# Key-sum of the linear attention: vector-engine running total, one closing set of matmuls, and the reuse of the bias buffer for it

A Trainium2 kernel in raw Bass, reviewed for correctness before it was run.

## The reference

~~~python
import numpy as np
import jax
import jax.numpy as jnp
def _softmax(x, axis=-1):
    return jax.nn.softmax(x, axis=axis)
def _gelu(x):
    return jax.nn.gelu(x, approximate=True)
def _silu(x):
    return jax.nn.silu(x)
def _sigmoid(x):
    return jax.nn.sigmoid(x)
def _layernorm(x, axis=-1, eps=1e-05):
    m = jnp.mean(x, axis=axis, keepdims=True)
    v = jnp.var(x, axis=axis, keepdims=True)
    return (x - m) / jnp.sqrt(v + eps)
def _scatter_add(tgt, idx, src, axis=0):
    return tgt.at[idx].add(src)
def _segment_sum(src, seg, n):
    return jax.ops.segment_sum(src, seg, n)
kernel_name = 'mk_gps_d1_gnn_r8_2c2934'
def setup_inputs(seed: int=0):
    np.random.seed(seed)
    _w = jnp.asarray
    def _rec_inputs():
        import jax
        import jax.numpy as jnp
        _gk = jax.random.key(seed)
        x = -6.415e-05 + 1 * jax.random.normal(jax.random.fold_in(_gk, 1), (1250, 1024), jnp.float32)
        src = jax.random.randint(jax.random.fold_in(_gk, 2), (40000,), 0, 1250, jnp.int32)
        dst = jax.random.randint(jax.random.fold_in(_gk, 3), (40000,), 0, 1250, jnp.int32)
        _o = jnp.argsort(dst, stable=True)
        src = src[_o]
        dst = dst[_o]
        edge_type_8 = jax.random.randint(jax.random.fold_in(_gk, 12), (40000,), 0, 8, jnp.int32)
        return (x, src, dst, edge_type_8)
    x, src, dst, edge_type_8 = _rec_inputs()
    def _L0_gnn_setup():
        import jax, jax.numpy as jnp
        import numpy as np
        N, D, R, E = (1250, 1024, 8, 10000)
        def _rgcn(x, edge_index, edge_type, weight, root, bias):
            src, dst = (edge_index[0], edge_index[1])
            msgs = x[src]
            out = x @ root + bias
            n = x.shape[0]
            for r in range(weight.shape[0]):
                mask = (edge_type == r).astype(x.dtype)
                sums = jax.ops.segment_sum(msgs * mask[:, None], dst, num_segments=n)
                cnt = jax.ops.segment_sum(mask, dst, num_segments=n)
                mean = sums / jnp.maximum(cnt, 1.0)[:, None]
                out = out + mean @ weight[r]
            return out
        key = jax.random.key(seed)
        ks = jax.random.split(key, 8)
        s = 1.0 / np.sqrt(D)
        x = jax.random.normal(ks[0], (N, D), dtype=jnp.float32)
        edge_index = jax.random.randint(ks[1], (2, E), 0, N, dtype=jnp.int64)
        edge_type = jax.random.randint(ks[2], (E,), 0, R, dtype=jnp.int64)
        weight = jax.random.normal(ks[3], (R, D, D), dtype=jnp.float32) * s
        root = jax.random.normal(ks[4], (D, D), dtype=jnp.float32) * s
        bias = jnp.zeros((D,), dtype=jnp.float32)
        w_gate = jax.random.normal(ks[5], (2 * D, D), dtype=jnp.float32) * (1.0 / np.sqrt(2 * D))
        b_gate = jnp.zeros((D,), dtype=jnp.float32)
        return {'x': x, 'edge_index': edge_index, 'edge_type': edge_type, 'weight': weight, 'root': root, 'bias': bias, 'w_gate': w_gate, 'b_gate': b_gate}
    _L0_gnn_all = _L0_gnn_setup()
    _L0_gnn_in = {k: v for k, v in _L0_gnn_all.items() if k in ('weight', 'root', 'bias', 'w_gate', 'b_gate')}
    del _L0_gnn_all
    def _L0_mix_setup():
        import jax, jax.numpy as jnp
        import numpy as np
        DIM = 1024
        HEADS = 16
        DIM_HEAD = 64
        SCALE = DIM_HEAD ** (-0.5)
        def _split_heads(t):
            b, n, _ = t.shape
            return t.reshape(b, n, HEADS, DIM_HEAD).transpose(0, 2, 1, 3)
        key = jax.random.key(seed)
        ks = jax.random.split(key, 7)
        init = lambda k, shape: jax.random.normal(k, shape, dtype=jnp.float32) * shape[0] ** (-0.5)
        return {'x': jax.random.normal(ks[0], (4, 512, DIM), dtype=jnp.float32), 'Wq': init(ks[1], (DIM, HEADS * DIM_HEAD)), 'Wk': init(ks[2], (DIM, HEADS * DIM_HEAD)), 'Wv': init(ks[3], (DIM, HEADS * DIM_HEAD)), 'Wg': init(ks[4], (DIM, HEADS * DIM_HEAD)), 'bg': jnp.zeros((HEADS * DIM_HEAD,), dtype=jnp.float32), 'Wo': init(ks[5], (HEADS * DIM_HEAD, DIM))}
    _L0_mix_all = _L0_mix_setup()
    _L0_mix_in = {k: v for k, v in _L0_mix_all.items() if k in ('Wq', 'Wk', 'Wv', 'Wg', 'bg', 'Wo')}
    del _L0_mix_all
    def _L0_ffn_setup():
        import jax, jax.numpy as jnp
        import numpy as np
        SEQ, BATCH, D_IN, D_LAT = (512, 64, 1024, 1024)
        key = jax.random.key(seed)
        ks = jax.random.split(key, 5)
        scale = 0.02
        d_cat = D_IN + D_LAT
        return {'x': jax.random.normal(ks[0], (SEQ, BATCH, D_IN), dtype=jnp.float32), 'W_f': jax.random.normal(ks[1], (D_LAT, d_cat), dtype=jnp.float32) * scale, 'b_f': jnp.zeros((D_LAT,), dtype=jnp.float32), 'W_i': jax.random.normal(ks[2], (D_LAT, d_cat), dtype=jnp.float32) * scale, 'b_i': jnp.zeros((D_LAT,), dtype=jnp.float32), 'W_o': jax.random.normal(ks[3], (D_LAT, d_cat), dtype=jnp.float32) * scale, 'b_o': jnp.zeros((D_LAT,), dtype=jnp.float32), 'W_c': jax.random.normal(ks[4], (D_LAT, d_cat), dtype=jnp.float32) * scale, 'b_c': jnp.zeros((D_LAT,), dtype=jnp.float32)}
    _L0_ffn_all = _L0_ffn_setup()
    _L0_ffn_in = {k: v for k, v in _L0_ffn_all.items() if k in ('W_f', 'b_f', 'W_i', 'b_i', 'W_o', 'b_o', 'W_c', 'b_c')}
    del _L0_ffn_all
    return {'x': x, 'src': src, 'dst': dst, 'edge_type_8': edge_type_8, 'L0_gnn_weight': _L0_gnn_in['weight'], 'L0_gnn_root': _L0_gnn_in['root'], 'L0_gnn_bias': _L0_gnn_in['bias'], 'L0_gnn_w_gate': _L0_gnn_in['w_gate'], 'L0_gnn_b_gate': _L0_gnn_in['b_gate'], 'L0_mix_Wq': _L0_mix_in['Wq'], 'L0_mix_Wk': _L0_mix_in['Wk'], 'L0_mix_Wv': _L0_mix_in['Wv'], 'L0_mix_Wg': _L0_mix_in['Wg'], 'L0_mix_bg': _L0_mix_in['bg'], 'L0_mix_Wo': _L0_mix_in['Wo'], 'L0_ffn_W_f': _L0_ffn_in['W_f'], 'L0_ffn_b_f': _L0_ffn_in['b_f'], 'L0_ffn_W_i': _L0_ffn_in['W_i'], 'L0_ffn_b_i': _L0_ffn_in['b_i'], 'L0_ffn_W_o': _L0_ffn_in['W_o'], 'L0_ffn_b_o': _L0_ffn_in['b_o'], 'L0_ffn_W_c': _L0_ffn_in['W_c'], 'L0_ffn_b_c': _L0_ffn_in['b_c']}
def reference(x, src, dst, edge_type_8, L0_gnn_weight, L0_gnn_root, L0_gnn_bias, L0_gnn_w_gate, L0_gnn_b_gate, L0_mix_Wq, L0_mix_Wk, L0_mix_Wv, L0_mix_Wg, L0_mix_bg, L0_mix_Wo, L0_ffn_W_f, L0_ffn_b_f, L0_ffn_W_i, L0_ffn_b_i, L0_ffn_W_o, L0_ffn_b_o, L0_ffn_W_c, L0_ffn_b_c):
    import jax
    import jax.numpy as jnp
    def _L0_gnn_ref(x, edge_index, edge_type, weight, root, bias, w_gate, b_gate):
        import jax, jax.numpy as jnp
        import numpy as np
        N, D, R, E = (1250, 1024, 8, 10000)
        def _rgcn(x, edge_index, edge_type, weight, root, bias):
            src, dst = (edge_index[0], edge_index[1])
            msgs = x[src]
            out = x @ root + bias
            n = x.shape[0]
            for r in range(weight.shape[0]):
                mask = (edge_type == r).astype(x.dtype)
                sums = jax.ops.segment_sum(msgs * mask[:, None], dst, num_segments=n)
                cnt = jax.ops.segment_sum(mask, dst, num_segments=n)
                mean = sums / jnp.maximum(cnt, 1.0)[:, None]
                out = out + mean @ weight[r]
            return out
        u = _rgcn(x, edge_index, edge_type, weight, root, bias)
        z = jnp.concatenate([u, x], axis=1) @ w_gate + b_gate
        h = jnp.tanh(u) * z + x * (1.0 - z)
        return h
    def _L0_mix_ref(x, Wq, Wk, Wv, Wg, bg, Wo):
        import jax, jax.numpy as jnp
        import numpy as np
        DIM = 1024
        HEADS = 16
        DIM_HEAD = 64
        SCALE = DIM_HEAD ** (-0.5)
        def _split_heads(t):
            b, n, _ = t.shape
            return t.reshape(b, n, HEADS, DIM_HEAD).transpose(0, 2, 1, 3)
        q = _split_heads(x @ Wq)
        k = _split_heads(x @ Wk)
        v = _split_heads(x @ Wv)
        g = _split_heads(x @ Wg + bg)
        q = jax.nn.elu(q) + 1.0
        k = jax.nn.elu(k) + 1.0
        g = jax.nn.sigmoid(g)
        kv = jnp.einsum('bhnd,bhne->bhde', k, v)
        k_sum = k.sum(axis=-2)
        z = 1.0 / jnp.clip(jnp.einsum('bhnd,bhd->bhn', q, k_sum), 1e-06)
        out = jnp.einsum('bhnd,bhde->bhne', q * SCALE, kv)
        out = out * z[..., None] * g
        b, h, n, d = out.shape
        out = out.transpose(0, 2, 1, 3).reshape(b, n, h * d)
        return out @ Wo
    def _L0_ffn_ref(x, W_f, b_f, W_i, b_i, W_o, b_o, W_c, b_c):
        import jax, jax.numpy as jnp
        import numpy as np
        SEQ, BATCH, D_IN, D_LAT = (512, 64, 1024, 1024)
        d_lat = W_f.shape[0]
        W_all = jnp.concatenate([W_f, W_i, W_o, W_c], axis=0)
        b_all = jnp.concatenate([b_f, b_i, b_o, b_c], axis=0)
        batch = x.shape[1]
        h0 = jnp.zeros((batch, d_lat), dtype=x.dtype)
        c0 = jnp.zeros((batch, d_lat), dtype=x.dtype)
        def step(carry, x_t):
            h, c = carry
            z = jnp.concatenate([h, x_t], axis=-1)
            gates = z @ W_all.T + b_all
            f_t = jax.nn.sigmoid(gates[:, 0 * d_lat:1 * d_lat])
            i_t = jax.nn.sigmoid(gates[:, 1 * d_lat:2 * d_lat])
            o_t = jax.nn.sigmoid(gates[:, 2 * d_lat:3 * d_lat])
            g_t = jnp.tanh(gates[:, 3 * d_lat:4 * d_lat])
            c_t = f_t * c + i_t * g_t
            h_t = o_t * jnp.tanh(c_t)
            return ((h_t, c_t), h_t)
        _, hidden_states = jax.lax.scan(step, (h0, c0), x)
        return hidden_states
    edge_index = jnp.stack([src, dst])
    xn = _layernorm(x, axis=-1)
    x = x + _L0_gnn_ref(xn, edge_index, edge_type_8, L0_gnn_weight, L0_gnn_root, L0_gnn_bias, L0_gnn_w_gate, L0_gnn_b_gate) + _L0_mix_ref(xn[None], L0_mix_Wq, L0_mix_Wk, L0_mix_Wv, L0_mix_Wg, L0_mix_bg, L0_mix_Wo)[0]
    x = x + _L0_ffn_ref(_layernorm(x, axis=-1)[None], L0_ffn_W_f, L0_ffn_b_f, L0_ffn_W_i, L0_ffn_b_i, L0_ffn_W_o, L0_ffn_b_o, L0_ffn_W_c, L0_ffn_b_c)[0]
    return x
_drawn_inputs = setup_inputs
def setup_inputs(seed=0):
    import zlib
    import numpy as np
    out = dict(_drawn_inputs(seed))
    spreads = {'L0_gnn_bias': (0.0, 0.1),
     'L0_gnn_b_gate': (0.0, 0.1),
     'L0_mix_bg': (0.0, 2.0),
     'L0_ffn_b_f': (0.0, 0.1),
     'L0_ffn_b_i': (0.0, 2.0),
     'L0_ffn_b_o': (0.0, 2.0),
     'L0_ffn_b_c': (0.0, 0.8)}
    factors = {'L0_mix_Wq': 26.677,
     'L0_mix_Wk': 8.0,
     'L0_mix_Wv': 8.0,
     'L0_mix_Wg': 8.0,
     'L0_mix_Wo': 8.0,
     'L0_ffn_W_i': 4.693,
     'L0_ffn_W_o': 4.389}
    for name, (base, spread) in spreads.items():
        noise = np.random.default_rng([zlib.crc32(name.encode()), seed]).standard_normal(out[name].shape)
        drawn = base * np.exp(spread * noise) if base else spread * noise
        out[name] = jnp.asarray(drawn.astype(out[name].dtype))
    for name, factor in factors.items():
        out[name] = (out[name] * factor).astype(out[name].dtype)
    return out
~~~

## The kernel before

This version passed the check below.

Parts that the change does not touch are left out, as marked.

~~~python
from contextlib import ExitStack
import concourse.bass as bass
from concourse import mybir
F32 = mybir.dt.float32
F32R = mybir.dt.float32r
BF16 = mybir.dt.bfloat16
I16 = mybir.dt.int16
I32 = mybir.dt.int32
ALU = mybir.AluOpType
ACT = mybir.ActivationFunctionType
AX = mybir.AxisListType
N = 1250
D = 1024
E = 40000
R = 8
T = 10
P = N // T
K = D // 128
H = 512
HEAD = 64
PAIRS = D // (2 * HEAD)
EC = E // P
B = R * T
CAP = 5
SLOTS = CAP * 128
MAX_ROUNDS = -(-E // SLOTS)
SORTED = E + (MAX_ROUNDS + 1) * SLOTS
KEY = 128
NO_ROW = 4096
LN_EPS = 1e-5
CB = 8
COUNTS = EC // CB
V_, G_, ROOT_, GATEX_, K_, Q_, O_ = range(7)
STAGES_A = 7
STORED = 4
INPUT_, CELL_, OUTPUT_ = range(3)
STAGES_E = 3
CONSTS = 3
TILE_IN = 32
KV_COPIES = 4
# ... lines 41 to 44 left out
OFFSETS_AT = (ROOT_, 2)
PLACES = 12
# ... lines 47 to 72 left out
def build(nc, x, src, dst, edge_type, weight, root, bias, w_gate, b_gate, Wq, Wk, Wv, Wg, bg, Wo,
          W_i, b_i, W_o, b_o, W_c, b_c, out):
    with ExitStack() as ctx:
        def sem(name):
            return ctx.enter_context(nc.semaphore(name))
        def dram(name, shape, dt=F32):
            return nc.dram_tensor(name, shape, dt).ap()
# ... lines 80 to 91 left out
        top = [up(nc.sbuf_base)]
        def at(offset, name, shape, dt=F32):
            return nc.alloc_sbuf_tensor_at(name, shape, dt, offset=offset)
        def put(name, shape, dt=F32):
            size = {F32: 4, F32R: 4, I32: 4, BF16: 2}[dt]
            for n in shape[1:]:
                size *= n
            a = at(top[0], name, shape, dt)
            top[0] += up(size)
            return a
        ident = put("ident", [128, 128])
        iota = put("iota", [128, P])
        meta = put("meta", [128, B + 8], I32)
        inv = put("inv", [128, B])
        ksum = put("ksum", [128, PAIRS, 2])
        stats = put("stats", [128, 16])
        den = put("den", [128, 16])
        ones2 = put("ones2", [128, 2])
        idx = put("idx", [128, 2, 8], I32)
        bias_at = top[0]
        bias_sb = put("bias_sb", [128, D])
        pay_at = top[0]
        pay = put("pay", [128, EC, 2], I32)
        pos = put("pos", [128, EC], I32)
        Whi = put("Whi", [128, K, D], F32R)
        Wlo = put("Wlo", [128, K, D], F32R)
        Wraw = put("Wraw", [128, K, D])
        free = top[0]
        aThi = put("aThi", [128, T, K, P], F32R)
        aTlo = put("aTlo", [128, T, K, P], F32R)
        io_at = top[0]
        io = put("io", [128, 2, D])
        res = put("res", [128, 2, D])
        small_at = top[0]
        kv = at(small_at, "kv", [128, PAIRS, 128])
        qT = at(small_at + 4096, "qT", [128, K, P])
        raw_edges = at(free + (T - 1) * K * P * 4, "raw_edges", [128, 3, EC], I32)
        top[0] = small_at
        bucket = put("bucket", [128, EC])
        node = put("node", [128, EC])
        cum = put("cum", [128, B + 1])
        per = put("per", [128, B])
        off = put("off", [128, B])
# ... lines 135 to 137 left out
        scan = put("scan", [128, 2, EC])
        sel = at(pay_at + EC * 8, "sel", [128, EC])
        oh_node = at(step_at, "oh_node", [128, CB, P], BF16)
        oh_bucket = at(step_at + up(CB * P * 2), "oh_bucket", [128, CB, B], BF16)
        assert top[0] <= small_at + 8096 and step_at + up(CB * P * 2) + CB * B * 2 <= small_at + 8096
        top[0] = free
# ... lines 144 to 147 left out
        OH = put("OH", [128, 2, CAP, P], F32R)
        Ghi = put("Ghi", [128, 2, D], F32R)
        Glo = put("Glo", [128, 2, D], F32R)
        U = put("U", [128, T, D])
        assert top[0] <= nc.sbuf_usable_end
        keybase = at(bias_at + B * CAP * 8, "keybase", [128, B])
        pay_all = at(bias_at, "pay_all", [128, B, CAP, 2], I32)
        idx_all = at(pay_at, "idx_all", [128, B, CAP], I32)
        loc_all = at(pay_at + up(B * CAP * 4), "loc_all", [128, B, CAP])
        assert 2 * up(B * CAP * 4) <= EC * 12
        uThi = at(free, "uThi", [128, 2, K, P], F32R)
        uTlo = at(free + up(8 * K * P), "uTlo", [128, 2, K, P], F32R)
        th_at = free + 2 * up(8 * K * P)
        th = at(th_at, "th", [128, 2, D])
        tile_at = (th_at + 8 * D, free + up(4 * T * K * P) + up(4 * K * P))
        ld = [at(tile_at[i], f"ld{i}", [128, 3, D]) for i in range(2)]
        assert tile_at[0] + 12 * D <= free + up(4 * T * K * P) and tile_at[1] + 12 * D <= top[0] - 4 * T * D
        x1s = at(small_at, "x1s", [128, 2, D])
        ones = at(io_at, "ones", [128, P])
        before = at(io_at + 512, "before", [128, P])
        place = at(io_at + 1024, "place", [128, 2, EC])
        nobody = at(io_at + 1024 + 8 * EC, "nobody", [128, 2 * (SORTED - E) // 128], I32)
        acc = ctx.enter_context(nc.psum_tensor("acc", [128, 2, 2, H], F32))
        tp = ctx.enter_context(nc.psum_tensor("tp", [128, 2, H], F32))
        aux = ctx.enter_context(nc.psum_tensor("aux", [128, 2, H], F32))
        tpv = tp[:, :, 0:4 * P]
        turned_weight = (aux, tp)
        degrees = aux[0:P, 1, 256:256 + B]
        def as_blocks(a):
            return a.rearrange("p (h b) n -> p h (b n)", h=2)
        w_raw = [sem(f"w_raw{k}") for k in range(K)]
        w_hi, w_lo = sem("w_hi"), sem("w_lo")
        kstep = sem("kstep")
        x_in = [sem(f"x_in{i}") for i in range(2)]
        ln_done, xn_st = sem("ln_done"), [sem(f"xn_st{i}") for i in range(2)]
        turned, at_hi, at_lo = sem("turned"), sem("at_hi"), sem("at_lo")
        bias_in = sem("bias_in")
        evac = sem("evac")
        sig = sem("sig")
        res_st = [sem(f"res_st{i}") for i in range(2)]
        acc_st = [sem(f"acc_st{i}") for i in range(2)]
        neg, expd = sem("neg"), sem("expd")
        kv_done, kv_sb = sem("kv_done"), sem("kv_sb")
        q_turned, q_T, num_done, num_out, o_turned, ot_hi, ot_lo = (
            sem(n) for n in ("q_turned", "q_T", "num_done", "num_out", "o_turned", "ot_hi", "ot_lo"))
        const, edges_in, sent = sem("const"), sem("edges_in"), sem("sent")
        edges_made = sem("edges_made")
        dve_step, pool_step = sem("dve_step"), sem("pool_step")
        passed_dve, passed_pool = sem("passed_dve"), sem("passed_pool")
        sort_cum, sort_sum, sort_off, pos_done, scattered = (
            sem(n) for n in ("sort_cum", "sort_sum", "sort_off", "pos_done", "scattered"))
        cnt_oh, cnt_mm, inv_done, meta_done = (
            sem(n) for n in ("cnt_oh", "cnt_mm", "inv_done", "meta_done"))
        pay_in, tables = sem("pay_in"), sem("tables")
        u_in = sem("u_in")
        idx_ready, oh_ready = sem("idx_ready"), sem("oh_ready")
        raw_in = [sem(f"raw_in{c}") for c in range(CAP)]
        g_zero, g_hi, g_lo, agg = sem("g_zero"), sem("g_hi"), sem("g_lo"), sem("agg")
        mean_out, m_turned, mt_hi, mt_lo, acc_free = (
            sem(n) for n in ("mean_out", "m_turned", "mt_hi", "mt_lo", "acc_free"))
        kv_zero, sort_const, keybase_done, table_step = (
            sem(n) for n in ("kv_zero", "sort_const", "keybase_done", "table_step"))
        less_xn = sem("less_xn")
        b_out = sem("b_out")
# ... lines 212 to 223 left out
        A_TILES = STAGES_A * T
# ... lines 225 to 229 left out
        LO_CREDIT, AGG_CREDIT, ACC_CREDIT = CAP, 2, 2
# ... lines 231 to 235 left out
        def _(sp):
# ... lines 237 to 246 left out
            def store_tile(s, t):
                if s == G_:
                    sp.wait_ge(sig, t + 1)
                else:
                    sp.wait_ge(evac, s * T + t + 1)
                move_tile(sp, scratch_a[s][rows(t), :], res[0:P, t % 2, :], res_st[t % 2])
            load_io(0, x)
# ... lines 254 to 257 left out
            for s in range(STAGES_A):
                if s in biases_a:
                    if s > G_:
                        sp.wait_ge(evac, s * T)
                    load_bias(biases_a[s])
                if s > V_:
                    load_w(s + 1, weights_a[s + 1] if s + 1 < STAGES_A else weight[0])
                if s == Q_:
                    for t in range(2):
                        sp.wait_ge(kv_done, T - 1 + t)
                        load_io(t, g_d)
                if s == O_:
# ... lines 270 to 272 left out
                for t in range(T):
# ... lines 274 to 293 left out
                    if s == K_ and t >= 1 and t + 1 < T:
                        sp.wait_ge(kv_done, t)
                        load_io(t + 1, v_d)
                    if s == Q_ and t >= 1 and t + 1 < T:
                        sp.wait_ge(num_out, t)
                        load_io(t + 1, g_d)
                    if s == O_ and t >= 1 and t + 1 < T:
                        sp.wait_ge(evac, s * T + t)
                        load_io(t + 1, x)
                if s == STORED - 1:
                    for i in range(2):
                        sp.wait_ge(res_st[i], TILE_IN * STORED * (T // 2))
                        sp.wait_ge(xn_st[i], TILE_IN * (T // 2))
            def load_sums(first, last):
# ... lines 308 to 310 left out
            load_sums(0, 3)
            sp.wait_ge(evac, A_TILES)
            sp.wait_ge(kstep, A_TILES * K)
            sp.wait_ge(acc_st[0], TILE_IN * (T // 2))
# ... lines 315 to 367 left out
            for s in range(STAGES_E):
# ... lines 369 to 372 left out
                for t in range(T):
# ... lines 374 to 391 left out
                    sp.wait_ge(made_e[s], t + 1)
                    move_tile(sp, (gi_d, tc_d, out)[s][rows(t), :], res[0:P, t % 2, :], e_st[t % 2])
            for i in range(2):
                sp.wait_ge(e_st[i], TILE_IN * STAGES_E * (T // 2))
                sp.wait_ge(xn_st[i], TILE_IN * (T // 2))
                sp.wait_ge(x1_st[i], TILE_IN * (T // 2))
                sp.wait_ge(acc_st[i], TILE_IN * (T // 2))
        @block.tensor
        def _(pe):
            def split_product(slot, lhs_hi, lhs_lo, k, signal=kstep):
                first, last = k == 0, k == K - 1
                for a, w, start, stop in ((lhs_hi, Whi, first, False), (lhs_hi, Wlo, False, False),
                                          (lhs_lo, Whi, False, last)):
                    for h in range(2):
                        mm = nc.tensor.matmul(acc[0:P, slot, h, :], a, w[:, k, h * H:(h + 1) * H],
                                              start=start, stop=stop)
                mm.then_inc(signal, 1)
            def turn(source):
                for k in range(K):
                    tr = nc.tensor.transpose(tp[:, k // 4, (k % 4) * P:(k % 4 + 1) * P],
                                             source[:, k * 128:(k + 1) * 128], ident[0:P, 0:P])
                return tr
            def turn_x(t):
                pe.wait_ge(ln_done, t + 1)
                if t:
                    pe.wait_ge(at_lo, t)
                turn(io[0:P, t % 2, :]).then_inc(turned, 1)
            def kv_tile(t):
                pe.wait_ge(evac, K_ * T + t + 1)
                pe.wait_ge(x_in[t % 2], io_count(K_, t))
                for h in range(PAIRS):
                    cols = slice(h * 128, (h + 1) * 128)
                    nc.tensor.matmul(tp[:, h // 4, (h % 4) * 128:(h % 4 + 1) * 128], res[0:P, t % 2, cols],
                                     io[0:P, t % 2, cols], start=(t == 0 and h % 4 == 0), stop=(t == T - 1),
                                     skip_group_check=True)
                    mm = nc.tensor.matmul(aux[:, 0, 2 * h:2 * h + 2], res[0:P, t % 2, cols], ones2[0:P, :],
                                          start=(t == 0 and h == 0), stop=(t == T - 1), skip_group_check=True)
                mm.then_inc(kv_done, 1)
            def turn_q(t):
                pe.wait_ge(evac, Q_ * T + t + 1)
                if t == 0:
                    pe.wait_ge(kv_sb, KV_COPIES)
                else:
                    pe.wait_ge(ot_lo, t)
                turn(res[0:P, t % 2, :]).then_inc(q_turned, 1)
            def numerator(t):
                pe.wait_ge(q_T, t + 1)
                if t:
                    pe.wait_ge(num_out, t)
                for h in range(PAIRS):
                    nc.tensor.matmul(acc[0:P, t % 2, h // 4, (h % 4) * 128:(h % 4 + 1) * 128], qT[:, h, :],
                                     kv[:, h, :], start=True, stop=True)
                    mm = nc.tensor.matmul(aux[0:P, 1, 2 * h:2 * h + 2], qT[:, h, :], ksum[:, h, :],
                                          start=True, stop=True)
                mm.then_inc(num_done, 1)
            def turn_o(t):
                pe.wait_ge(num_out, t + 1)
                pe.wait_ge(q_T, t + 1)
                turn(res[0:P, t % 2, :]).then_inc(o_turned, 1)
            def sort_sums():
                pe.wait_ge(sort_cum, 1)
                pe.wait_ge(sort_const, 3)
                nc.tensor.matmul(aux[0:P, 1, 0:B], ones[0:P, :], per[0:P, :], start=True, stop=True)
                nc.tensor.matmul(aux[0:P, 1, 128:128 + B], before[0:P, :], per[0:P, :],
                                 start=True, stop=True).then_inc(sort_sum, 1)
            def count_step(n):
                pe.wait_ge(cnt_oh, 2 * (n + 1))
                for j in range(CB):
                    mm = nc.tensor.matmul(degrees, oh_node[0:P, j, :], oh_bucket[0:P, j, :],
                                          start=(n == 0 and j == 0), stop=(n == COUNTS - 1 and j == CB - 1))
                mm.then_inc(cnt_mm, 1)
            def sums(i, slot, blocks):
                for c in blocks:
# ... lines 465 to 472 left out
                    for part, start, stop in ((Ghi, c == 0, False), (Glo, False, c == CAP - 1)):
                        for h in range(2):
                            mm = nc.tensor.matmul(aux[0:P, h, :], OH[:, slot, c, :],
                                                  part[:, g, h * H:(h + 1) * H], start=start, stop=stop)
                    mm.then_inc(agg, 1)
            def turn_mean(i):
                pe.wait_ge(mean_out, i + 1)
# ... lines 480 to 509 left out
            def tile_a(s, t):
# ... lines 511 to 515 left out
                elif q >= 2:
                    pe.wait_ge(evac, q - 1)
                if s == V_:
                    pe.wait_ge(at_lo, t + 1)
# ... lines 520 to 536 left out
            def bucket_step(i, slot, weight_count, last=False):
                for k in range(K):
# ... lines 539 to 544 left out
                    split_product(slot, mThi[:, slot, k, :], mTlo[:, slot, k, :], k)
            pe.wait_ge(evac, A_TILES)
            with pe.Fori(0, rounds) as rnd:
                i0 = rnd * B
# ... lines 549 to 569 left out
            def turn_weight(s, k):
# ... lines 571 to 573 left out
                if k == 1:
                    pe.wait_ge(et_lo, 1 if s == 1 else T)
                if (s - 1) * K + k >= 2:
                    pe.wait_ge(w2_lo, K * s + k - 1)
# ... lines 578 to 581 left out
            def turn_x1(t):
# ... lines 583 to 587 left out
                if t == 1:
                    pe.wait_ge(w2_lo, 2 * K)
                turn(io[0:P, t % 2, :]).then_inc(x1_turned, 1)
            turn_u(0)
            for t in range(T):
# ... lines 593 to 623 left out
        def _(act):
# ... lines 625 to 655 left out
            def turned_means(i, slot):
                act.wait_ge(m_turned, i + 1)
                act.wait_ge(kstep, A_TILES * K if is_first(i) else i * K + (A_TILES - 1) * K)
                nc.scalar.copy(as_blocks(mThi[:, slot, :, :]), tpv).then_inc(mt_hi, 1)
            def split_relation(stage, blocks):
# ... lines 661 to 702 left out
            for s in range(STAGES_A):
                for t in range(T):
# ... lines 705 to 730 left out
                    if s == V_:
# ... lines 732 to 734 left out
                        nc.scalar.copy(res[0:P, t % 2, :], acc[0:P, t % 2, :, :].rearrange("p h n -> p (h n)")
                                       ).then_inc(evac, 1)
                    if s == G_:
                        act.wait_ge(evac, s * T + t + 1)
                        nc.scalar.activation(res[0:P, t % 2, :], res[0:P, t % 2, :], ACT.Sigmoid).then_inc(sig, 1)
                    if s in (K_, Q_):
                        act.wait_ge(neg, (s - K_) * T + t + 1)
                        nc.scalar.activation(res[0:P, t % 2, :], res[0:P, t % 2, :], ACT.Exp).then_inc(expd, 1)
                    if s == O_:
                        act.wait_ge(evac, s * T + t + 1)
                        move_tile(act, acc_d[rows(t), :], res[0:P, t % 2, :], acc_st[t % 2])
            act.wait_ge(meta_done, 2)
# ... lines 747 to 786 left out
            for s in range(STAGES_E):
                for t in range(T):
# ... lines 789 to 793 left out
                    f = ACT.Tanh if s == CELL_ else ACT.Sigmoid
                    nc.scalar.activation(res[0:P, t % 2, :], res[0:P, t % 2, :], f).then_inc(e_act, 1)
                    if s == CELL_:
                        act.wait_ge(cell, t + 1)
                        nc.scalar.activation(res[0:P, t % 2, :], res[0:P, t % 2, :], ACT.Tanh).then_inc(cell_th, 1)
        @block.vector
        def _(dve):
# ... lines 801 to 825 left out
            def ln_x(t):
                dve.wait_ge(x_in[t % 2], io_count(V_, t))
                layer_norm(io[0:P, t % 2, :]).then_inc(ln_done, 1)
            def lo_of_turned(out_hi, out_lo, hi, count, done):
                dve.wait_ge(hi, count)
# ... lines 831 to 838 left out
            def sort_offsets():
# ... lines 840 to 847 left out
                chain(nc.vector.tensor_scalar(stats[0:P, 15:16], stats[0:P, 15:16], float(SLOTS - 1),
                                              1.0 / SLOTS, ALU.add, ALU.mult))
                nc.vector.tensor_scalar(meta[0:P, B:B + 1], stats[0:P, 15:16], -0.4995, None,
                                        ALU.add).then_inc(meta_done, 1)
            def place_buckets(first, count):
                def offsets(b):
# ... lines 854 to 856 left out
                for b in range(first, first + count):
                    if b + 1 < first + count:
                        step.inc(offsets(b + 1))
                    chain(nc.vector.tensor_tensor(sel[0:P, :], sel[0:P, :], place[0:P, b % 2, :], ALU.add))
                if first + count == B:
                    nc.vector.tensor_copy(pos[0:P, :], sel[0:P, :]).then_inc(pos_done, 1)
            def count_step(n):
                if n:
                    dve.wait_ge(cnt_mm, n)
                for out_oh, value, width in ((oh_node, node, P), (oh_bucket, bucket, B)):
                    nc.vector.tensor_tensor(
                        out_oh[0:P, :, :], value[0:P, n * CB:(n + 1) * CB].unsqueeze(2).to_broadcast([P, CB, width]),
                        iota[0:P, 0:width].unsqueeze(1).to_broadcast([P, CB, width]), ALU.is_equal).then_inc(cnt_oh, 1)
            def in_degrees():
                dve.wait_ge(cnt_mm, COUNTS)
                nc.vector.tensor_scalar(inv[0:P, :], degrees, 1.0, None, ALU.max).then_inc(inv_done, 1)
                dve.wait_ge(inv_done, 1)
                nc.vector.reciprocal(inv[0:P, :], inv[0:P, :]).then_inc(inv_done, 1)
            def product(slot):
                return acc[0:P, slot, :, :].rearrange("p h n -> p (h n)")
            def elu_plus_one(s, t):
                n = (s - K_) * T + t
                dve.wait_ge(kstep, K * (s * T + t + 1))
                nc.vector.tensor_scalar(res[0:P, t % 2, :], product(t % 2), 0.0, None, ALU.min).then_inc(neg, 1)
                dve.wait_ge(expd, n + 1)
                nc.vector.scalar_tensor_tensor(res[0:P, t % 2, :], product(t % 2), 0.0, res[0:P, t % 2, :],
                                               ALU.max, ALU.add).then_inc(evac, 1)
            def kv_to_sbuf():
                dve.wait_ge(kv_done, T)
                both = tp[:, :, :].rearrange("p h (b n) -> p (h b) n", n=128)
                for h in range(2):
                    part, cols = slice(h * HEAD, (h + 1) * HEAD), slice(h * HEAD, (h + 1) * HEAD)
                    nc.vector.tensor_copy(kv[part, :, cols], both[part, :, cols]).then_inc(kv_sb, 1)
                    nc.vector.tensor_copy(ksum[part, :, h], aux[part, 0, h:2 * PAIRS:2]).then_inc(kv_sb, 1)
            def attend(t):
                dve.wait_ge(num_done, t + 1)
                chain(nc.vector.tensor_scalar(den[0:P, :], aux[0:P, 1, 0:2 * PAIRS], 1e-6, None, ALU.max))
                chain(nc.vector.reciprocal(den[0:P, :], den[0:P, :]))
                heads = res[0:P, t % 2, :].rearrange("p (h e) -> p h e", e=HEAD)
                chain(nc.vector.scalar_tensor_tensor(
                    heads, product(t % 2).rearrange("p (h e) -> p h e", e=HEAD), float(HEAD) ** -0.5,
                    den[0:P, :].unsqueeze(2).to_broadcast([P, 2 * PAIRS, HEAD]), ALU.mult, ALU.mult))
                dve.wait_ge(x_in[t % 2], io_count(Q_, t))
                nc.vector.tensor_tensor(res[0:P, t % 2, :], res[0:P, t % 2, :], io[0:P, t % 2, :],
                                        ALU.mult).then_inc(num_out, 1)
            def free_res(s, t):
                q = s * T + t
                if s < STORED:
                    if q >= 2:
                        dve.wait_ge(res_st[t % 2], TILE_IN * (q // 2))
                elif s == K_:
                    if t < 2:
                        dve.wait_ge(res_st[t % 2], TILE_IN * STORED * T // 2)
                    else:
                        dve.wait_ge(kv_done, t - 1)
                elif s == Q_:
                    if t < 2:
                        dve.wait_ge(kv_done, T - 1 + t)
                    else:
                        dve.wait_ge(o_turned, t - 1)
                elif t < 2:
# ... lines 918 to 920 left out
            def finish_tile(s, t):
# ... lines 922 to 926 left out
                if s == O_:
                    dve.wait_ge(x_in[t % 2], io_count(O_, t))
                    nc.vector.tensor_tensor(res[0:P, t % 2, :], product(t % 2), io[0:P, t % 2, :],
                                            ALU.add).then_inc(evac, 1)
                else:
                    dve.wait_ge(bias_in, 16 * s)
                    nc.vector.tensor_tensor(res[0:P, t % 2, :], product(t % 2), bias_sb[0:P, :],
                                            ALU.add).then_inc(evac, 1)
            def tables_of_round(rnd):
                dve.wait_ge(pay_in, (rnd + 1) * (16 * B))
# ... lines 937 to 943 left out
                nc.vector.tensor_tensor(idx_all[:, :, :], idx_all[:, :, :].bitcast(F32), pay_all[:, :, :, 0],
                                        ALU.add).then_inc(tables, 1)
                dve.wait_ge(tables, rnd + 1)
            def edges_of_bucket(i, slot, b, first=False):
# ... lines 948 to 965 left out
            def u_add(i, slot, t):
                dve.wait_ge(kstep, i * K + (A_TILES + 1) * K)
                dve.sem_inc(passed_dve, 1)
                u = U[0:P, bass.ds(t, 1), :].rearrange("p o n -> p (o n)")
                nc.vector.tensor_tensor(u, product(slot), u, ALU.add).then_inc(acc_free, 1)
            def split_relation(stage, blocks):
                for k in blocks:
# ... lines 973 to 1025 left out
            for s in range(STAGES_A):
                for t in range(T):
# ... lines 1028 to 1055 left out
                    if (s, t) == (O_, T - 3):
                        dve.wait_ge(kstep, (O_ * T + 6) * K)
                        dve.sem_inc(g_lo, LO_CREDIT)
                        edges_of_bucket(0, 0, 0, first=True)
                        edges_of_bucket(1, 1, 1, first=True)
                    if (s, t) == (O_, T - 2):
                        lo_part(0, 0, 0)
                        lo_part(0, 0, 1)
                    if (s, t) == (O_, T - 1):
                        lo_part(0, 0, 2)
                        lo_part(0, 0, 3)
                        split_relation(STAGES_A, range(0, 2))
                        lo_part(0, 0, 4)
                        split_relation(STAGES_A, range(2, 4))
                        lo_part(1, 1, 0)
                        lo_part(1, 1, 1)
                        split_relation(STAGES_A, range(4, 6))
                    if s >= Q_ and 2 <= n < T + 2:
                        lo_of_turned(aThi[:, n - 2, :, :], aTlo[:, n - 2, :, :], ot_hi, n - 1, ot_lo)
                    if t == T - 1 and s + 1 < STAGES_A:
                        split_stage(s + 1, range(0, 5))
                    if s >= Q_ and 1 <= n < T + 1:
                        attend(n - 1)
                    if t == T - 1 and s + 1 < STAGES_A:
                        split_stage(s + 1, range(5, 6))
                    if s != V_:
                        finish_tile(s, t)
                    if t == T - 1 and s + 1 < STAGES_A:
                        split_stage(s + 1, range(6, K))
                    if (s, t) == (O_, T - 1):
                        lo_of_means(0, 0)
                        split_relation(STAGES_A, range(6, K))
            dve.wait_ge(meta_done, 2)
            rounds = dve.value_load(meta[0:1, B:B + 1], min_val=1, max_val=MAX_ROUNDS)
            with dve.Fori(0, rounds) as rnd:
                i0 = rnd * B
                stage0 = rnd * R + STAGES_A
                relation_work(i0, 0, stage0, first=True)
                with dve.Fori(1, R - 1) as r:
                    relation_work(i0 + r * T, r * T, stage0 + r)
                relation_work(i0 + (R - 1) * T, (R - 1) * T, stage0 + (R - 1), last=True)
                u_add(i0 + (B - 1), 1, T - 1)
                with dve.If(rnd + 1 < rounds):
                    tables_of_round(rnd + 1)
                    round_start(i0 + B, stage0 + R)
                    dve.sem_inc(passed_dve, 1)
            dve.wait_ge(acc_free, rounds * B + ACC_CREDIT)
            dve.sem_inc(b_out, 1)
            def u_lo(t):
                lo_of_turned(uThi[:, t % 2, :, :], uTlo[:, t % 2, :, :], ut_hi, t + 1, ut_lo)
            def gate(t):
# ... lines 1107 to 1109 left out
                zx, att = ld[s][0:P, 0, :], ld[s][0:P, 2, :]
                nc.vector.tensor_tensor(zx, product(s), zx, ALU.add).then_inc(c_evac, 1)
                dve.wait_ge(less_xn, 2 * (t + 1))
                dve.wait_ge(c_evac, t + 1)
                chain(nc.vector.tensor_tensor(th[0:P, s, :], th[0:P, s, :], zx, ALU.mult))
                nc.vector.tensor_tensor(zx, th[0:P, s, :], att, ALU.add).then_inc(x1_made, 1)
            def ln_x1(t):
                dve.wait_ge(e_in[t % 2], TILE_IN * (t // 2 + 1))
                layer_norm(io[0:P, t % 2, :]).then_inc(ln2_done, 1)
            def x1_lo(t):
                lo_of_turned(aThi[:, t, :, :], aTlo[:, t, :, :], et_hi, t + 1, et_lo)
# ... lines 1121 to 1142 left out
            def finish_gate(s, t):
# ... lines 1144 to 1149 left out
                dve.wait_ge(kstep2, K * (T + q + 1))
                nc.vector.tensor_tensor(a, product(t % 2), bias_sb[0:P, :], ALU.add).then_inc(e_evac, 1)
                if s == INPUT_:
                    return
                dve.wait_ge(e_act, q + 1)
                dve.wait_ge(e_in[t % 2], TILE_IN * (s * (T // 2) + t // 2 + 1))
                if s == CELL_:
                    nc.vector.tensor_tensor(a, a, io[0:P, t % 2, :], ALU.mult).then_inc(cell, 1)
                else:
                    chain(nc.vector.tensor_tensor(a, a, io[0:P, t % 2, :], ALU.mult))
                    dve.wait_ge(x1s_in[t % 2], TILE_IN * (t // 2 + 1))
                    nc.vector.tensor_tensor(a, a, x1s[0:P, t % 2, :], ALU.add).then_inc(out_made, 1)
            for s in range(STAGES_E):
                for t in range(T):
# ... lines 1164 to 1171 left out
        def _(pool):
# ... lines 1173 to 1177 left out
            nc.gpsimd.iota(iota[:, :], pattern=[[1, P]], base=0, channel_multiplier=0,
                           allow_small_or_imprecise_dtypes=True).then_inc(const, 1)
            nc.gpsimd.memset(ones2[:, :], 1.0).then_inc(const, 1)
            step.wait(pool)
            nc.gpsimd.affine_select(out=ident[:, :], in_=ident[:, :], pattern=[[-1, 128]], base=0,
# ... lines 1183 to 1187 left out
            for k in range(2, T):
                chain(nc.gpsimd.tensor_scalar(part[k % 2], node[0:P, :], float(P * k), None, ALU.is_ge))
                step.inc(nc.gpsimd.tensor_tensor(bucket[0:P, :], bucket[0:P, :], part[k % 2], ALU.add))
            step.wait(pool)
            chain(nc.gpsimd.tensor_scalar(part[0], bucket[0:P, :], float(-P), None, ALU.mult))
            step.inc(nc.gpsimd.tensor_tensor(node[0:P, :], node[0:P, :], part[0], ALU.add))
            chain(nc.gpsimd.tensor_copy(part[1], raw_edges[0:P, 2, :]))
            chain(nc.gpsimd.tensor_scalar(part[1], part[1], float(T), None, ALU.mult))
            chain(nc.gpsimd.tensor_tensor(bucket[0:P, :], bucket[0:P, :], part[1], ALU.add))
            step.inc(nc.gpsimd.tensor_copy(pay[0:P, :, 0], raw_edges[0:P, 0, :]))
            chain(nc.gpsimd.tensor_scalar(part[0], bucket[0:P, :], float(KEY), None, ALU.mult))
            chain(nc.gpsimd.tensor_tensor(part[0], part[0], node[0:P, :], ALU.add))
            nc.gpsimd.tensor_copy(pay[0:P, :, 1], part[0]).then_inc(edges_made, 1)
            pool.wait_ge(turned, T)
            for i in range(2):
                pool.wait_ge(xn_st[i], TILE_IN * (T // 2))
            nc.gpsimd.memset(ones[:, :], 1.0).then_inc(sort_const, 1)
            nc.gpsimd.memset(before[:, :], 1.0).then_inc(sort_const, 1)
            step.inc(nc.gpsimd.memset(nobody[:, :], 1 << 20))
            pool.wait_ge(sort_const, 2)
            nc.gpsimd.affine_select(out=before[:, :], in_=before[:, :], pattern=[[1, P]], base=0,
                                    channel_multiplier=-1, compare_op=ALU.is_gt, fill=0.0).then_inc(sort_const, 1)
            step.wait(pool)
            pool.dma_start(sorted_d[E:SORTED, :].rearrange("(p n) c -> p (n c)", p=128),
                           nobody[:, :]).then_inc(sent, 16)
            pool.wait_ge(pos_done, 1)
            for j in range(EC):
                pool.indirect_dma_start(sorted_d, bass.IndirectOffsetOnAxis(ap=pos[0:P, j:j + 1], axis=0),
                                        pay[0:P, j, :], None).then_inc(scattered, 16)
            pool.wait_ge(evac, STORED * T)
            nc.gpsimd.iota(keybase[:, :], pattern=[[KEY, B]], base=0, channel_multiplier=0,
                           allow_small_or_imprecise_dtypes=True).then_inc(keybase_done, 1)
            def load_payloads(rnd):
                with pool.Fori(0, B) as b:
                    first = pool.value_load(meta[0:1, bass.ds(b, 1)], min_val=0, max_val=E) + rnd * SLOTS
                    pool.dma_start(pay_all[:, bass.ds(b, 1), :, :].rearrange("p o c e -> p (o c e)"),
                                   sorted_d[bass.ds(first, SLOTS), :].rearrange("(p c) e -> p (c e)", p=128)
                                   ).then_inc(pay_in, 16)
            pool.wait_ge(scattered, 16 * EC)
            pool.wait_ge(sent, 16)
            pool.wait_ge(meta_done, 2)
            load_payloads(0)
            pool.wait_ge(kstep, (O_ * T + 6) * K)
            nc.gpsimd.memset(Graw[:, :, :], 0.0).then_inc(g_zero, 1)
            pool.wait_ge(g_zero, 1)
            rounds = pool.value_load(meta[0:1, B:B + 1], min_val=1, max_val=MAX_ROUNDS)
            with pool.Fori(0, rounds) as rnd:
                with pool.Fori(0, B // 2) as m:
                    for slot in range(2):
                        i = rnd * B + m * 2 + slot
                        pool.wait_ge(idx_ready, i + 1)
# ... lines 1239 to 1248 left out
            for t in range(T):
                s = t % 2
                xn, att = ld[s][0:P, 1, :], ld[s][0:P, 2, :]
                pool.wait_ge(ld_in[s], 3 * TILE_IN * (t // 2 + 1))
                nc.gpsimd.tensor_tensor(att, att, xn, ALU.add).then_inc(less_xn, 1)
                pool.wait_ge(th_done, t + 1)
                nc.gpsimd.tensor_tensor(th[0:P, s, :], th[0:P, s, :], xn, ALU.subtract).then_inc(less_xn, 1)
def kernel(**inputs):
# ... lines 1257 to 1264 left out
    for name in names:
        a = np.ascontiguousarray(inputs[name])
        arrays[f"in_{name}"] = a
        args.append(nc.dram_tensor(f"in_{name}", a.shape, mybir.dt.from_np(a.dtype), kind="ExternalInput").ap())
    args.append(nc.dram_tensor("out_x", [N, D], F32, kind="ExternalOutput").ap())
# ... lines 1270 to 1273 left out
~~~

## The change

The attention denominator needs the sum of the transformed keys over all nodes. Instead of eight two-column matmuls for each of the ten key tiles, the vector engine adds each finished tile into `k_total`, and the tensor engine reduces that total over partitions once, after the last tile. `k_total` takes the space of `bias_sb`, which no stage needs after `GATEX_` until the rounds are over. The GpSimd engine, which later places `keybase` and the payloads there, now waits for the end of the key-value product.

~~~diff
--- before.py
+++ after.py
@@ -109,8 +109,9 @@
         ones2 = put("ones2", [128, 2])
         idx = put("idx", [128, 2, 8], I32)
         bias_at = top[0]
         bias_sb = put("bias_sb", [128, D])
+        k_total = at(bias_at, "k_total", [128, D])
         pay_at = top[0]
         pay = put("pay", [128, EC, 2], I32)
         pos = put("pos", [128, EC], I32)
         Whi = put("Whi", [128, K, D], F32R)
@@ -186,8 +187,9 @@
         sig = sem("sig")
         res_st = [sem(f"res_st{i}") for i in range(2)]
         acc_st = [sem(f"acc_st{i}") for i in range(2)]
         neg, expd = sem("neg"), sem("expd")
+        k_added = sem("k_added")
         kv_done, kv_sb = sem("kv_done"), sem("kv_sb")
         q_turned, q_T, num_done, num_out, o_turned, ot_hi, ot_lo = (
             sem(n) for n in ("q_turned", "q_T", "num_done", "num_out", "o_turned", "ot_hi", "ot_lo"))
         const, edges_in, sent = sem("const"), sem("edges_in"), sem("sent")
@@ -420,13 +422,16 @@
                 pe.wait_ge(evac, K_ * T + t + 1)
                 pe.wait_ge(x_in[t % 2], io_count(K_, t))
                 for h in range(PAIRS):
                     cols = slice(h * 128, (h + 1) * 128)
-                    nc.tensor.matmul(tp[:, h // 4, (h % 4) * 128:(h % 4 + 1) * 128], res[0:P, t % 2, cols],
-                                     io[0:P, t % 2, cols], start=(t == 0 and h % 4 == 0), stop=(t == T - 1),
-                                     skip_group_check=True)
-                    mm = nc.tensor.matmul(aux[:, 0, 2 * h:2 * h + 2], res[0:P, t % 2, cols], ones2[0:P, :],
-                                          start=(t == 0 and h == 0), stop=(t == T - 1), skip_group_check=True)
+                    mm = nc.tensor.matmul(tp[:, h // 4, (h % 4) * 128:(h % 4 + 1) * 128], res[0:P, t % 2, cols],
+                                          io[0:P, t % 2, cols], start=(t == 0 and h % 4 == 0), stop=(t == T - 1),
+                                          skip_group_check=True)
+                if t == T - 1:
+                    pe.wait_ge(k_added, T)
+                    for h in range(PAIRS):
+                        mm = nc.tensor.matmul(aux[:, 0, 2 * h:2 * h + 2], k_total[0:P, h * 128:(h + 1) * 128],
+                                              ones2[0:P, :], start=True, stop=True)
                 mm.then_inc(kv_done, 1)
             def turn_q(t):
                 pe.wait_ge(evac, Q_ * T + t + 1)
                 if t == 0:
@@ -880,8 +885,16 @@
                 nc.vector.tensor_scalar(res[0:P, t % 2, :], product(t % 2), 0.0, None, ALU.min).then_inc(neg, 1)
                 dve.wait_ge(expd, n + 1)
                 nc.vector.scalar_tensor_tensor(res[0:P, t % 2, :], product(t % 2), 0.0, res[0:P, t % 2, :],
                                                ALU.max, ALU.add).then_inc(evac, 1)
+            def add_up_k(t):
+                dve.wait_ge(evac, K_ * T + t + 1)
+                if t == 0:
+                    nc.vector.tensor_copy(k_total[0:P, :], res[0:P, 0, :]).then_inc(k_added, 1)
+                else:
+                    dve.wait_ge(k_added, t)
+                    nc.vector.tensor_tensor(k_total[0:P, :], k_total[0:P, :], res[0:P, t % 2, :],
+                                            ALU.add).then_inc(k_added, 1)
             def kv_to_sbuf():
                 dve.wait_ge(kv_done, T)
                 both = tp[:, :, :].rearrange("p h (b n) -> p (h b) n", n=128)
                 for h in range(2):
@@ -1079,8 +1092,10 @@
                     if t == T - 1 and s + 1 < STAGES_A:
                         split_stage(s + 1, range(5, 6))
                     if s != V_:
                         finish_tile(s, t)
+                    if s == K_:
+                        add_up_k(t)
                     if t == T - 1 and s + 1 < STAGES_A:
                         split_stage(s + 1, range(6, K))
                     if (s, t) == (O_, T - 1):
                         lo_of_means(0, 0)
@@ -1213,9 +1228,9 @@
             pool.wait_ge(pos_done, 1)
             for j in range(EC):
                 pool.indirect_dma_start(sorted_d, bass.IndirectOffsetOnAxis(ap=pos[0:P, j:j + 1], axis=0),
                                         pay[0:P, j, :], None).then_inc(scattered, 16)
-            pool.wait_ge(evac, STORED * T)
+            pool.wait_ge(kv_done, T)
             nc.gpsimd.iota(keybase[:, :], pattern=[[KEY, B]], base=0, channel_multiplier=0,
                            allow_small_or_imprecise_dtypes=True).then_inc(keybase_done, 1)
             def load_payloads(rnd):
                 with pool.Fori(0, B) as b:
~~~

## The check

The check is the build for the chip, then a run in the instruction-level simulator with its race detector on. The run must end, and the outputs must be finite and agree with the reference within bounds. The ways it can end:

A. it passes
B. a data race: two accesses to the same memory (SBUF, PSUM or DRAM) that nothing orders, a PSUM bank conflict among them
C. a semaphore race: a wait that different increments can meet, or an increment or clear that is not ordered with a wait and can change what the wait sees
D. deadlock or hang: instructions wait on each other for ever, whether the build finds the cycle, the simulator stops, or the run times out
E. NaN or inf turns up in an output or on the way
F. wrong values: finite, but they differ from the reference by more than the check allows
G. a read of memory that was never written or still holds another tile's data, or an access out of bounds
H. the build refuses the kernel: no space, an operand or instruction that the hardware rules do not allow, or a check of the builder such as low-precision accumulation
I. the chip stops the program with an error

## The review, before the run

**The shared SBUF region (riskiest).** `k_total` covers the 4096 bytes per partition at `bias_at`. `bias_sb` holds the same bytes, `pay_all` takes bytes 0 to 3200 (80·5·8), and `keybase` takes 3200 to 3520.

- Before: the last reader of `bias_sb` in this phase is `finish_tile(GATEX_, 9)` on the vector engine, which brings `evac` to 40. The first write of `k_total` follows `dve.wait_ge(evac, K_ * T + t + 1)`, which is 41 at t = 0. The last bias DMA was already awaited through `bias_in`. The K and Q tiles go through `elu_plus_one` and O adds `io`, so no bias is read there.
- After: `keybase` is written behind `pool.wait_ge(kv_done, T)`. The tenth `kv_done` sits on the last `k_total` matmul, behind `pe.wait_ge(k_added, T)` and `evac` 50. That orders all ten additions, all eight PE reads and the old bias reads before the iota. `load_payloads(0)` comes later on the same queue. The old wait, `evac` 40, would have been a race; it was replaced.

**`k_added`.** Only the vector engine increments it, once per K tile, ten in all. Trip t waits for t before the read-modify-write, and t = 0 is a copy, so nothing unwritten is read. PE waits for exactly 10.

**`res` slots.** `add_up_k(t)` is a new reader.
- Its own read follows the `evac` wait for that tile.
- Tile t+2 rewrites the slot after `add_up_k(t+1)` has waited for `k_added` ≥ t+1, so the read is finished.
- Q tile 0 reuses slot 0 after the wait for 9 in `add_up_k(9)`.
- Q tile 1 reuses slot 1 after `kv_done` 10, which implies `k_added` 10.
- PE reads of `res` and `io` are still covered by `kv_done` for every tile. `mm` is now the last `tp` matmul for t < 9 and the last `aux` matmul for t = 9, so the total stays ten.

**PSUM.** The eight outputs are disjoint column pairs of `aux` bank 0. Each has `start=True, stop=True`. A later start clears written-bits over the bank but leaves the earlier columns' data, as the Trainium skill's PSUM page states, and nothing accumulates onto them afterwards. `numerator` already uses this form in bank 1 and is read the same way. `degrees` and the sort sums lie in bank 1, so no open group is cut. Dropping `skip_group_check` is sound because each group closes at once; the `tp` groups keep it. `kv_to_sbuf` reads both buffers after `kv_done` 10.

**Deadlock.** PE's new wait comes after its wait for `evac` 50. On the vector engine `add_up_k(9)` directly follows `finish_tile(K_, 9)`, needs only `evac` 50 and `k_added` 9, and stands before the rest of `split_stage` and before `kv_to_sbuf`. No cycle forms there. GpSimd now resumes slightly later, around the start of Q. It would hang only if the vector engine waited for `keybase_done` or `pay_in` before finishing K. The tables feed `edges_of_bucket(0, 0, 0, first=True)` at (O_, T-3) and need `scattered` and all payload loads, so that wait belongs late. Its exact line is not shown, and this is the place that deserves the least trust.

**Shapes and numerics.** The stationary operand is [125, 128] and `ones2` is [125, 2], giving [128, 2], as before. All is fp32. Adding ten positive tiles first and then reducing over 125 partitions changes only the rounding. Rows above 125 are never read. One more semaphore leaves the visible count, about 80 before the hidden lines, below the 256 on the core, of which some are reserved.

Chances: A 90, B 3, C 1, D 2, E 0.5, F 1.5, G 0.5, H 1, I 0.5.

Forecast: A

## The result

The version passed the check.

## An earlier try

An earlier version of this change failed with a data race:

~~~text
RaceCondition: Single-core race (core 0)
WRITE(k_total_59) without proper synchronization with prior op WRITE(k_total_59) which is DVE instruction #786, but this WRITE is only synchronized with DVE instructions through #785.
Prior Instruction I-12053 : DVE TensorCopy wait:S[evac]>=41 out=[dt.float32@k_total_59_set:[[1024, 125], [1, 1024]]] in=[dt.float32@res_68_set:[[2048, 125], [1, 1024]]]  update:S[k_added]++1
Current Instruction I-12055 : DVE TensorCopy wait:S[evac]>=41 out=[dt.float32@k_total_59_set:[[1024, 125], [1, 1024]]] in=[dt.float32@res_68_set:[[2048, 125], [1, 1024]]]  update:S[k_added]++1
~~~

From that version to this one:

~~~diff
--- before.py
+++ after.py
@@ -1089,20 +1089,18 @@
                         split_stage(s + 1, range(0, 5))
                     if s >= Q_ and 1 <= n < T + 1:
                         attend(n - 1)
                     if t == T - 1 and s + 1 < STAGES_A:
                         split_stage(s + 1, range(5, 6))
                     if s != V_:
                         finish_tile(s, t)
                     if s == K_:
                         add_up_k(t)
-                    if s == K_:
-                        add_up_k(t)
                     if t == T - 1 and s + 1 < STAGES_A:
                         split_stage(s + 1, range(6, K))
                     if (s, t) == (O_, T - 1):
                         lo_of_means(0, 0)
                         split_relation(STAGES_A, range(6, K))
             dve.wait_ge(meta_done, 2)
             rounds = dve.value_load(meta[0:1, B:B + 1], min_val=1, max_val=MAX_ROUNDS)
             with dve.Fori(0, rounds) as rnd:
                 i0 = rnd * B
~~~

## Which parts matter

Each of these was run through the same check:

- the change without its part at lines 424 to 428 (from `nc.tensor.matmul(tp[:, h // 4, (h % 4) * 128:(h % 4 + 1) * 128], res[0`) of the kernel before: failed with a data race ("RaceCondition: Single-core race (core 0) / WRITE(keybase_91) without proper synchronization with prior op WRITE(k_total_59) which is DVE instruction #847, but this WRITE is only synchronized with DVE instructions through #846. / Prior Instruction I-12250 : DVE TensorTensor wait:S[k_added]>=9 out=[dt.float32@k_total_59_set:[[1024, 125], [1, 1024]]] in=[dt.float32@k_total_59_set:[[1024, 125], [1, 1024]], dt.float32@res_68_set+1024:[[2048, 125], [1, 1024]]] op=AluOpType.add  update:S[k_added]++1")
- the change without its part at lines 1217 to 1217 (from `pool.wait_ge(evac, STORED * T)`) of the kernel before: failed with a data race ("RaceCondition: Single-core race (core 0) / WRITE(keybase_91) without proper synchronization with prior op READ(k_total_59) which is PE instruction #2913, but this WRITE is only synchronized with PE instructions through #2194. / Prior Instruction I-4195 :  PE Matmult out=[dt.float32@aux_set+12:[[1024, 128], [1, 2]]] in=[dt.float32@ones2_56_set:[[2, 125], [1, 2]], dt.float32@k_total_59_set+768:[[1024, 125], [1, 128]]] start_tensor_calc=True stop_tensor_calc=True tile_size=(128, 128) tile_position=(0, 0) ")

## Why

Three compute engines now share the 4096 bytes per partition at `bias_at`, and each handover has its own wait.

**From the bias to the total.** The last bias add before the rounds is `finish_tile(GATEX_, 9)`, which brings `evac` to 40. The first write of `k_total` stands behind `dve.wait_ge(evac, K_ * T + t + 1)`, which is 41 at t = 0.

**Inside the total.** Trip t = 0 copies. Each later trip waits with `dve.wait_ge(k_added, t)`, so it reads a finished sum, and nothing unwritten is read.

Order on one engine is not enough here, as the earlier try shows. It called `add_up_k(t)` twice per tile. The two copies at t = 0 both waited only for `S[evac]>=41`, and the detector refused the second write. With a single call there is one copy, and every addition has its wait. Without a race check, the double call would also have added tiles 1 to 9 twice and let `k_added` reach 10 too soon (not run).

**From the total to the matmuls.** At t = 9 PE waits with `pe.wait_ge(k_added, T)`, that is 10. Only `add_up_k` increments `k_added`, ten times in all.

**From the matmuls to `keybase`.** `keybase` starts at byte 80·5·8 = 3200, so it covers floats 800 to 879 of each row. `pool.wait_ge(kv_done, T)` releases its iota. The tenth `kv_done` comes from the last matmul that reads `k_total`, itself behind `k_added` 10. This one wait therefore covers the PE reads and, through PE, the vector writes. Two runs show that both halves are needed:

- With the old PE code, `kv_done` 10 no longer implied `k_added` 10. The iota met the write that waits for `S[k_added]>=9`, which is trip t = 9.
- With the old `pool.wait_ge(evac, STORED * T)`, the iota met a PE read of `k_total_59_set+768`. That is h = 6, columns 768 to 895, which contain floats 800 to 879. Whether the vector writes were also unordered in that run is not shown, because the report names one pair.

**`res` slots.** The addition is a new reader of `res`. Before tile t+2 rewrites the slot, `add_up_k(t+1)` has waited for `k_added` of t+1. Q tile 0 is covered in the same way by the wait for 9 in `add_up_k(9)`. Q tile 1 waits for `kv_done` 10, which implies `k_added` 10.

**Counts of `kv_done`.** There is still one increment per tile. For t < 9 it sits on the last `tp` matmul; at t = 9 it sits on the last `aux` matmul. The existing waits of SP and the vector engine keep their meaning.

**PSUM and values.** Eight closed groups write disjoint column pairs of one bank. The Trainium skill's page on PSUM says that a starting matmul clears written-bits in the bank but leaves the data, and no later matmul adds to these columns before `kv_to_sbuf` reads them. The sum only changes its order, and the outputs agreed with the reference.

**What the evidence does not settle.** No run leaves out singly the inner waits of `add_up_k` or `pe.wait_ge(k_added, T)`. The need of the `evac` wait in `add_up_k` and of `pe.wait_ge(k_added, T)` is read from the code; that two writes with nothing between them are refused is supported by the earlier try. The bias loader and the vector code that waits for the tables stand partly in left-out lines; that they fit is shown only by the pass.

## On a chip

The pass does not show whether the kernel became faster, nor how the fp32 matmuls round on silicon; nothing shown measures either. The eight starts within one bank should behave alike on the chip, since the PSUM page reports as measured on trn2 that such a start clears bits and not data.

## The review in hindsight

The forecast was right. The deciding step was to follow `bias_at` through four names, `bias_sb`, `k_total`, `pay_all` and `keybase`, and to see that the tenth `kv_done` carries the order of both the vector writes and the PE reads to GpSimd. Its sentence "The old wait, `evac` 40, would have been a race; it was replaced" is what the run with that part left out shows.

It also named `pe.wait_ge(k_added, T)` as a link of that chain, which the other run supports, though it took out the new matmuls together with the wait. Its remark that `k_added` rises "once per K tile" excludes the double call on which the earlier try broke.

One estimate was loose. "GpSimd now resumes slightly later" was not counted: from `evac` 40 to `kv_done` 10 lies the whole K stage, unless the wait for `pos_done` or the scatters before it hold GpSimd that long anyway. The deadlock question it left to hidden lines was fair, and the pass answers it.

## What to carry to other kernels

When a buffer gets a new tenant, list every name placed on those bytes and find, for each neighbouring pair of tenants, a wait that covers the last reads and the last writes. A single completion count can release the next tenant only if its last increment stands behind all users; here it did so only because PE itself waited for the vector engine. Two vector-engine writes to the same bytes also need something that orders them under this check: the earlier try failed on two copies in program order.
